# A change to a kernel

A Trainium2 kernel in Tile for eight cores. Each change is traced through the code before it is run; then its result is given, and at the end why.

## The reference

~~~python
import numpy as np
import jax
import jax.numpy as jnp
def _softmax(x, axis=-1):
    return jax.nn.softmax(x, axis=axis)
def _gelu(x):
    return jax.nn.gelu(x, approximate=True)
def _silu(x):
    return jax.nn.silu(x)
def _sigmoid(x):
    return jax.nn.sigmoid(x)
def _layernorm(x, axis=-1, eps=1e-05):
    m = jnp.mean(x, axis=axis, keepdims=True)
    v = jnp.var(x, axis=axis, keepdims=True)
    return (x - m) / jnp.sqrt(v + eps)
def _scatter_add(tgt, idx, src, axis=0):
    return tgt.at[idx].add(src)
def _segment_sum(src, seg, n):
    return jax.ops.segment_sum(src, seg, n)
kernel_name = 'mk_adaln_d1_jaxref_r8_f7d8bc'
def setup_float32(seed: int=0):
    np.random.seed(seed)
    _w = jnp.asarray
    def _L0_attn_setup():
        import jax, jax.numpy as jnp
        import numpy as np
        DECAY = 0.9
        key = jax.random.key(0)
        ks = jax.random.split(key, 8)
        B, L, d_model = (4, 256, 128)
        d_state = 16
        d_inner = 2 * d_model
        x = jax.random.normal(ks[0], (B, L, d_model), dtype=jnp.float32)
        Win = jax.random.normal(ks[1], (d_model, d_inner), dtype=jnp.float32) / np.sqrt(d_model)
        bin_ = jnp.zeros((d_inner,), dtype=jnp.float32)
        Bp = jax.random.normal(ks[2], (d_inner, d_state), dtype=jnp.float32) * 0.01
        Cp = jax.random.normal(ks[3], (d_state, d_inner), dtype=jnp.float32) * 0.01
        Dp = jnp.ones((d_inner,), dtype=jnp.float32)
        Wout = jax.random.normal(ks[4], (d_inner, d_model), dtype=jnp.float32) / np.sqrt(d_inner)
        bout = jnp.zeros((d_model,), dtype=jnp.float32)
        return {'x': x, 'Win': Win, 'bin_': bin_, 'Bp': Bp, 'Cp': Cp, 'Dp': Dp, 'Wout': Wout, 'bout': bout}
    _L0_attn_in = _L0_attn_setup()
    def _L0_ffn_setup():
        import jax, jax.numpy as jnp
        import numpy as np
        E = 8
        K = 2
        D = 128
        F = 512
        EPS = 1e-05
        def _layernorm(h, g, b):
            mu = h.mean(axis=-1, keepdims=True)
            var = ((h - mu) ** 2).mean(axis=-1, keepdims=True)
            return (h - mu) * jax.lax.rsqrt(var + EPS) * g[:, None, :] + b[:, None, :]
        key = jax.random.key(0)
        ks = jax.random.split(key, 8)
        B, S = (2, 256)
        x = jax.random.normal(ks[0], (B, S, D), dtype=jnp.float32)
        Wr = jax.random.normal(ks[1], (D, E), dtype=jnp.float32) / np.sqrt(D)
        br = jnp.zeros((E,), dtype=jnp.float32)
        W1 = jax.random.normal(ks[2], (E, D, F), dtype=jnp.float32) / np.sqrt(D)
        b1 = jnp.zeros((E, F), dtype=jnp.float32)
        g1 = jnp.ones((E, F), dtype=jnp.float32)
        be1 = jnp.zeros((E, F), dtype=jnp.float32)
        W2 = jax.random.normal(ks[3], (E, F, D), dtype=jnp.float32) / np.sqrt(F)
        b2 = jnp.zeros((E, D), dtype=jnp.float32)
        g2 = jnp.ones((E, D), dtype=jnp.float32)
        be2 = jnp.zeros((E, D), dtype=jnp.float32)
        return {'x': x, 'Wr': Wr, 'br': br, 'W1': W1, 'b1': b1, 'g1': g1, 'be1': be1, 'W2': W2, 'b2': b2, 'g2': g2, 'be2': be2}
    _L0_ffn_in = _L0_ffn_setup()
    _L0_c = _w((lambda *s: np.random.randn(*s).astype(np.float32) * 0.05)(16, 128))
    _L0_wmod = _w((lambda *s: np.random.randn(*s).astype(np.float32) * 0.05)(128, 6 * 128) * 128 ** (-0.5))
    _d = {'L0_attn_x': _L0_attn_in['x'], 'L0_attn_Win': _L0_attn_in['Win'], 'L0_attn_bin_': _L0_attn_in['bin_'], 'L0_attn_Bp': _L0_attn_in['Bp'], 'L0_attn_Cp': _L0_attn_in['Cp'], 'L0_attn_Dp': _L0_attn_in['Dp'], 'L0_attn_Wout': _L0_attn_in['Wout'], 'L0_attn_bout': _L0_attn_in['bout'], 'L0_ffn_Wr': _L0_ffn_in['Wr'], 'L0_ffn_br': _L0_ffn_in['br'], 'L0_ffn_W1': _L0_ffn_in['W1'], 'L0_ffn_b1': _L0_ffn_in['b1'], 'L0_ffn_g1': _L0_ffn_in['g1'], 'L0_ffn_be1': _L0_ffn_in['be1'], 'L0_ffn_W2': _L0_ffn_in['W2'], 'L0_ffn_b2': _L0_ffn_in['b2'], 'L0_ffn_g2': _L0_ffn_in['g2'], 'L0_ffn_be2': _L0_ffn_in['be2'], 'L0_c': _L0_c, 'L0_wmod': _L0_wmod}
    _x0 = _d['L0_attn_x']
    _d['L0_attn_x'] = jax.random.normal(jax.random.fold_in(jax.random.key(0), 1), (16, 512, 128), dtype=_x0.dtype)
    del _x0
    return _d
def reference_float32(L0_attn_x, L0_attn_Win, L0_attn_bin_, L0_attn_Bp, L0_attn_Cp, L0_attn_Dp, L0_attn_Wout, L0_attn_bout, L0_ffn_Wr, L0_ffn_br, L0_ffn_W1, L0_ffn_b1, L0_ffn_g1, L0_ffn_be1, L0_ffn_W2, L0_ffn_b2, L0_ffn_g2, L0_ffn_be2, L0_c, L0_wmod):
    def _L0_attn_ref(x, Win, bin_, Bp, Cp, Dp, Wout, bout):
        import jax, jax.numpy as jnp
        import numpy as np
        DECAY = 0.9
        B, L, _ = x.shape
        d_inner, d_state = Bp.shape
        xi = jax.nn.silu(x @ Win + bin_)
        xt_seq = jnp.swapaxes(xi, 0, 1)
        def step(h, xt):
            h = h * DECAY + xt[:, :, None] * Bp[None, :, :]
            y = jnp.einsum('bij,ji->bi', h, Cp) + Dp * xt
            return (h, y)
        h0 = jnp.zeros((B, d_inner, d_state), dtype=x.dtype)
        _, ys = jax.lax.scan(step, h0, xt_seq)
        y = jnp.swapaxes(ys, 0, 1)
        return y @ Wout + bout
    def _L0_ffn_ref(x, Wr, br, W1, b1, g1, be1, W2, b2, g2, be2):
        import jax, jax.numpy as jnp
        import numpy as np
        E = 8
        K = 2
        D = 128
        F = 512
        EPS = 1e-05
        def _layernorm(h, g, b):
            mu = h.mean(axis=-1, keepdims=True)
            var = ((h - mu) ** 2).mean(axis=-1, keepdims=True)
            return (h - mu) * jax.lax.rsqrt(var + EPS) * g[:, None, :] + b[:, None, :]
        B, S, _ = x.shape
        xt = x.reshape(-1, D)
        logits = xt @ Wr + br
        p = jax.nn.softmax(logits, axis=-1)
        probs, idx = jax.lax.top_k(p, K)
        probs = probs / probs.sum(axis=-1, keepdims=True)
        h = jnp.einsum('td,edf->etf', xt, W1) + b1[:, None, :]
        h = _layernorm(jax.nn.relu(h), g1, be1)
        y = jnp.einsum('etf,efd->etd', h, W2) + b2[:, None, :]
        y = _layernorm(jax.nn.relu(y), g2, be2)
        gate = (jax.nn.one_hot(idx, E, dtype=x.dtype) * probs[..., None]).sum(axis=1)
        out = jnp.einsum('te,etd->td', gate, y)
        return out.reshape(B, S, D)
    x = L0_attn_x
    mod = (_silu(L0_c) @ L0_wmod).reshape(L0_c.shape[0], 6, 1, -1)
    sa, ca, ga, sb, cb, gb = (mod[:, 0], mod[:, 1], mod[:, 2], mod[:, 3], mod[:, 4], mod[:, 5])
    ga = (2 * (ga >= 0) - 1) * jnp.maximum(jnp.abs(ga), 0.25)
    gb = (2 * (gb >= 0) - 1) * jnp.maximum(jnp.abs(gb), 0.25)
    h = _layernorm(x, axis=-1) * (1 + ca) + sa
    x = x + ga * _L0_attn_ref(h, L0_attn_Win, L0_attn_bin_, L0_attn_Bp, L0_attn_Cp, L0_attn_Dp, L0_attn_Wout, L0_attn_bout)
    h = _layernorm(x, axis=-1) * (1 + cb) + sb
    x = x + gb * _L0_ffn_ref(h, L0_ffn_Wr, L0_ffn_br, L0_ffn_W1, L0_ffn_b1, L0_ffn_g1, L0_ffn_be1, L0_ffn_W2, L0_ffn_b2, L0_ffn_g2, L0_ffn_be2)
    return x
_drawn_inputs = setup_float32
def setup_float32(seed=0):
    import zlib
    import numpy as np
    out = dict(_drawn_inputs(seed))
    spreads = {'L0_attn_bin_': (0.0, 0.301),
     'L0_attn_Dp': (1.0, 0.2),
     'L0_attn_bout': (0.0, 0.1),
     'L0_ffn_br': (0.0, 0.1),
     'L0_ffn_b1': (0.0, 0.3),
     'L0_ffn_g1': (1.0, 0.2),
     'L0_ffn_be1': (0.0, 0.363),
     'L0_ffn_b2': (0.0, 0.376),
     'L0_ffn_g2': (1.0, 0.2),
     'L0_ffn_be2': (0.0, 0.451)}
    factors = {'L0_attn_Bp': 8.0, 'L0_attn_Cp': 8.0}
    for name, (base, spread) in spreads.items():
        noise = np.random.default_rng([zlib.crc32(name.encode()), seed]).standard_normal(out[name].shape)
        drawn = base * np.exp(spread * noise) if base else spread * noise
        out[name] = jnp.asarray(drawn.astype(out[name].dtype))
    for name, factor in factors.items():
        out[name] = (out[name] * factor).astype(out[name].dtype)
    return out
def setup_inputs():
    return {k: jnp.asarray(v).astype(jnp.bfloat16) for k, v in setup_float32(0).items()}
def reference(**inputs):
    out = reference_float32(**{k: v.astype(jnp.float32) for k, v in inputs.items()})
    return jax.tree.map(lambda v: v.astype(jnp.bfloat16), out)
~~~

## The kernel

This version passes the check below. Parts that the changes do not touch are left out, as marked.

~~~python
from concourse import mybir
import concourse.bass as bass
from concourse.libnrt import PhysicalAddress, get_dma_mask_from_physical
ACT = mybir.ActivationFunctionType
ALU = mybir.AluOpType
AX = mybir.AxisListType
ET = mybir.EngineType
BF = mybir.dt.bfloat16
F32 = mybir.dt.float32
U32 = mybir.dt.uint32
EPS = 1e-5
def input_shard_spec():
    cores = ("core_a", "core_b", "hbm")
    return {"L0_attn_x": (cores, None, None), "L0_c": (cores, None)}
def wait(n):
    for _ in range(n):
        yield
def pump(g, n=1):
    for _ in range(n):
        next(g, None)
def kernel(tc, ins, outs):
    nc = tc.nc
    out = outs[0]
    x = ins["L0_attn_x"]
    with (
        nc.allow_non_contiguous_dma(reason="small parameter vectors"),
# ... lines 27 to 39 stand in the diff
        rows1 = cp.tile([4, 128], BF, name="rows1")
# ... lines 41 to 44 left out
        bp = cp.tile([128, 2, 16], BF, name="bp")
# ... lines 46 to 69 stand in the diff
        nc.scalar.dma_start(out=rows0[:], in_=ins["L0_c"][:, :])
        nc.sync.dma_start(out=x_sb[:, 1], in_=xv[:, 1])
        nc.scalar.dma_start(out=wmod[:], in_=ins["L0_wmod"][:, :])
        nc.gpsimd.dma_start(out=cpt[:], in_=ins["L0_attn_Cp"][:, :])
        nc.gpsimd.dma_start(out=bp[:], in_=ins["L0_attn_Bp"].rearrange("(j p) s -> p j s", p=128))
# ... lines 75 to 91 stand in the diff
        ldw1(2, 2)
        ldw2(4, 2)
# ... lines 94 to 102 stand in the diff
        gab = cp.tile([128, 2, 2, 128], F32, name="gab")
        gat = cp.tile([128, 2, 2, 128], BF, name="gat")
        wws = cp.tile([128, 2, 2, 128], BF, name="wws")
        pvf = cp.tile([128, 2, 2], F32, name="pvf")
# ... lines 107 to 116 stand in the diff
            g = gsrc[i][:, b * 128 : b * 128 + 128]
            nc.vector.tensor_scalar(sgn[:, i, b], g, 0.0, 0.5, ALU.is_ge, ALU.subtract)
            nc.vector.scalar_tensor_tensor(gab[:, i, b], sgn[:, i, b], 4.0, g, ALU.mult, ALU.mult)
            nc.vector.scalar_tensor_tensor(gat[:, i, b], gab[:, i, b], 0.5, sgn[:, i, b], ALU.max, ALU.mult)
# ... lines 121 to 127 stand in the diff
            yield
            nc.vector.tensor_tensor(rem[:], sil[:], sp[:, 0], ALU.subtract)
            nc.vector.tensor_copy(sp[:, 1], rem[:])
            nc.vector.tensor_tensor(sp[:, 2], rem[:], sp[:, 1], ALU.subtract)
# ... lines 132 to 138 stand in the diff
            gmm(0)
            nc.vector.tensor_tensor(bc[:], bp[:], ct2[:, 0:32].rearrange("p (j s) -> p j s", j=2), ALU.mult)
            nc.vector.tensor_reduce(wsc[:], bc[:], AX.X, ALU.add)
            nc.scalar.copy(pvf[:].rearrange("p a j -> p (a j)"), ct2[:, 32:36])
            for i in range(2):
                sc = wsc[:] if i == 0 else pvf[:, 1]
                nc.gpsimd.tensor_tensor(wws[:, i], wout[:], sc.unsqueeze(2).broadcast_to([128, 2, 128]), ALU.mult)
            yield
            m_v = mg[:, 0, 0:8].rearrange("p (i b) -> p i b", b=2)
            nc.vector.tensor_copy(mod[:, 0::2], m_v[:, 0::2])
            nc.vector.tensor_scalar(mod[:, 1::2], m_v[:, 1::2], 1.0, None, ALU.add)
# ... lines 150 to 161 stand in the diff
                    nc.tensor.matmul(
# ... lines 163 to 165 left out
                        start=k == 0,
# ... lines 167 to 178 stand in the diff
                    nc.scalar.activation(w2g[:, e, c, 0:128], w2[:, e, c], ACT.Copy, scale=vecf[:, 1, e, c : c + 1])
# ... lines 180 to 197 stand in the diff
            ve = wp.tile([128, 8], F32, name="ve")
            nc.vector.tensor_scalar(ve[:, :n], var_ap, EPS, None, ALU.add)
            nc.gpsimd.tensor_tensor(out_ap, ve[:, :n], nhalf[:, :n], ALU.pow)
        def ln_gen(src, xsrc, dst, b, name, i, gaps, cpy=None):
            mv = wp.tile([128, 4, 2], F32, name=name + "mv")
            st = wp.tile([128, 4, 6], F32, name=name + "st")
            for t in range(4):
                nc.vector.bn_stats(st[:, t], src[:, t])
            for t in range(4):
                nc.vector.bn_aggr(mv[:, t], st[:, t])
            rs = wp.tile([128, 4], F32, name=name + "rs")
            rsqrt(rs[:], mv[:, :, 1], 4)
            if cpy is not None:
                nc.scalar.copy(cpy[:], src)
            yield from wait(gaps[0])
            xn = wp.tile([128, 4, 128], BF, name=name + "xn")
            on_act = b == 1 and i == 0
            if on_act:
                nmr = wp.tile([128, 4], F32, name=name + "nmr")
                nc.vector.scalar_tensor_tensor(nmr[:], mv[:, :, 0], -1.0, rs[:], ALU.mult, ALU.mult)
            for t in range(4):
                if on_act:
                    nc.scalar.activation(xn[:, t], xsrc[:, t], ACT.Identity, bias=nmr[:, t : t + 1], scale=rs[:, t : t + 1])
# ... lines 221 to 227 stand in the diff
            if b == 0:
                nc.vector.tensor_scalar(dst[:], tp[:], mod[:, 2 * i + 1, b : b + 1], mod[:, 2 * i, b : b + 1], ALU.mult, ALU.add)
            else:
                nc.scalar.activation(dst[:], tp[:], ACT.Identity, bias=mod[:, 2 * i, b : b + 1], scale=mod[:, 2 * i + 1, b : b + 1])
        def phase1(b, R):
            hT = wp.tile([128, 512], BF, name="hT")
            yield from ln_gen(x_sb[:, b], x_sb[:, b], hT, b, "l1", 0, (1, 1, 1))
            yield
            xi = wp.tile([128, 2, 512], BF, name="xi")
            for j in range(2):
                u = zt(name="u")
# ... lines 239 to 252 stand in the diff
            yield
            z1 = wp.tile([128, 512], BF, name="z1")
            nc.vector.tensor_tensor_scan(z1[:], dec[:], si[:], 0.0, ALU.mult, ALU.add)
            yield
            z1v = z1[:].rearrange("d (p t) -> d t p", t=4)
# ... lines 258 to 274 stand in the diff
            mx = wp.tile([128, 4, 8], F32, name="mx")
            mi = wp.tile([128, 4, 8], U32, name="mi")
            for t in range(4):
# ... lines 278 to 283 stand in the diff
            nc.vector.tensor_tensor(df[:], mx[:, :, 0], mx[:, :, 1], ALU.subtract)
            ab = wp.tile([128, 2, 4], F32, name="ab")
            nc.vector.tensor_tensor(ab[:, 0], ix[:, :, 0], ix[:, :, 1], ALU.min)
            nc.vector.tensor_tensor(ab[:, 1], ix[:, :, 0], ix[:, :, 1], ALU.max)
            sw = wp.tile([128, 4], F32, name="sw")
            nc.vector.tensor_tensor(sw[:], ix[:, :, 0], ix[:, :, 1], ALU.is_lt)
            oh = wp.tile([128, 2, 4, 8], F32, name="oh")
            nc.vector.tensor_tensor(
                oh[:].rearrange("p k t e -> p (k t) e"),
                ab[:].rearrange("p k t -> p (k t)").unsqueeze(2).broadcast_to([128, 8, 8]),
                iota8[:].unsqueeze(1).broadcast_to([128, 8, 8]),
                ALU.is_equal,
            )
            nc.vector.scalar_tensor_tensor(df[:], sw[:], 0.5, df[:], ALU.subtract, ALU.mult)
# ... lines 298 to 327 stand in the diff
                H["h"] = hp.tile([128, 4, 512], BF, name="h")
                H["hs"] = hp.tile([128, 4, 512], BF, name="hs")
            h, hs = H["h"], H["hs"]
            z = zt(name="zf")
            nc.tensor.matmul(z[:], w1[:, e, c * 128 : c * 128 + 128], R["x2T"][:], start=True, stop=True)
            nc.scalar.activation(h[:, c], z[:], ACT.Relu, bias=vecf[:, 0, e, c : c + 1])
            n = hs_split[b]
            if c < n:
                nc.gpsimd.tensor_tensor(hs[:, c], h[:, c], h[:, c], ALU.mult)
            if c == 3:
                nc.vector.tensor_tensor(hs[:, n:4], h[:, n:4], h[:, n:4], ALU.mult)
# ... lines 339 to 345 left out
        def mm2s(H, t):
            o = (t % 2) * 130
            for c in range(4):
                nc.tensor.matmul(H["Q"][:, t // 2, o + 129 : o + 130], H["hs"][:, c, t * 128 : t * 128 + 128], ones[:, 0:1], start=c == 0, stop=c == 3)
        def select(e, H, R, k):
            if e == 0 and k == 0:
                R["S"] = wp.tile([128, 2, 4, 130], F32, name="S")
            S = R["S"]
            Qv = H["Q"][:, :, 0:260].rearrange("p a (b f) -> p a b f", b=2)
            Sv = S[:, k].rearrange("p (a b) f -> p a b f", a=2)
            if e == k:
                nc.vector.tensor_copy(Sv, Qv)
            elif e - k in range(1, 7):
# ... lines 359 to 427 stand in the diff
        pump(A)
        pump(A)
# ... lines 430 to 435 stand in the diff
        nc.gpsimd.memset(w2g[:, :, :, 128:130], 1.0)
        scale_w2(0, nc.gpsimd)
        pump(A)
        pump(B)
        pump(A)
        pump(A)
        pump(B)
        pump(A)
        scale_w2(1, nc.gpsimd)
        pump(B)
        pump(B)
        pump(M)
        pump(A)
        pump(A)
        scale_w2(2, nc.gpsimd)
        pump(A)
        pump(B)
# ... lines 453 to 482 stand in the diff
                    select(steps[s - 1][1], Hs[s - 1], Rs[steps[s - 1][0]], k)
            if b == 1 and e == 0:
# ... lines 485 to 491 stand in the diff
                mm2(e, Hs[s], t)
                if t >= 2:
                    mm2s(Hs[s], 2 * t - 4)
                    mm2s(Hs[s], 2 * t - 3)
                pump(bg[b], 1)
                if L1 is not None:
# ... lines 498 to 506 stand in the diff
            for arm in tc.SwitchCoreId([ET.Pool, ET.SP, ET.Activation], n=128):
# ... lines 508 to 511 left out
                dst = peers[0]
                dpa = PhysicalAddress.from_phys(dst, node_id=arm.node_id_4)
# ... lines 514 to 519 left out
                else:
                    mask = get_dma_mask_from_physical(pa.phys, dst)
                    for b in range(2):
                        cc.remote_dma(every[:, b, rank], mine[:, b], remote_sem=cc.sems[b], pid=dpa.pnc, routing_id=dpa.rid, dma_engine_mask=mask)
~~~

## The check

Each version is built for the chip and then run in the instruction-level simulator with its race detector on. The run must end, and the outputs must be finite and agree with the reference within bounds. A version can fail by a data race, a semaphore race, a deadlock, NaN or inf, wrong values, a read of memory that it has not written, or a refusal by the build. The simulator fills memory that was never written with NaN and refuses most reads of bytes that still belong to an earlier tile. Tile gives a tile its slot at its first write; tiles of one tag take their slots in the order in which the code first writes them, while other ready work may be reordered; a deadlock over slots is found when the kernel is built.

## Change 1, to the kernel above

~~~diff
--- before.py
+++ after.py
@@ -27,13 +27,15 @@
         tc.sbuf_pool(name="const", bufs=1) as cp,
         tc.sbuf_pool(name="work", bufs=2) as wp,
         tc.sbuf_pool(name="hp", bufs=3) as hp,
-        tc.psum_pool(name="psz", bufs=3) as pz,
-        tc.psum_pool(name="pst", bufs=1) as pt,
+        tc.psum_pool(name="psz", bufs=2) as pz,
+        tc.psum_pool(name="pst", bufs=2) as pt,
         tc.psum_pool(name="psq", bufs=2) as pq,
         tc.manual_schedule(engines={ET.PE, ET.DVE, ET.Activation, ET.Pool, ET.SP}),
     ):
         def zt(name="z", dt=F32):
             return pz.tile([128, 512], dt, name=name, tag="z")
+        def tt_(name="T", dt=F32):
+            return pt.tile([128, 512], dt, name=name, tag="T")
         x_sb = cp.tile([128, 2, 4, 128], BF, name="x_sb")
         xv = x.rearrange("b (p t) d -> p b t d", t=4)
         rows0 = cp.tile([2, 128], BF, name="rows0")
@@ -46,24 +48,27 @@
         cpt = cp.tile([16, 256], BF, name="cpt")
         bout = cp.tile([1, 128], BF, name="bout")
         wr = cp.tile([128, 8], BF, name="wr")
-        br = cp.tile([1, 8], BF, name="br")
+        br = cp.tile([128, 8], BF, name="br")
+        erow = cp.tile([128, 128], BF, name="erow")
         w1 = cp.tile([128, 8, 512], BF, name="w1")
         w2 = cp.tile([128, 8, 4, 128], BF, name="w2")
-        ebv = cp.tile([8, 2, 128], BF, name="ebv")
-        eb2 = cp.tile([16, 128], BF, name="eb2")
+        ebt = cp.tile([128, 128], BF, name="ebt")
+        b2p = cp.tile([128, 128], BF, name="b2p")
+        selb = cp.tile([128, 128], BF, name="selb")
         ident = cp.tile([128, 128], BF, name="ident")
-        ones = cp.tile([128, 512], BF, name="ones")
+        ones = cp.tile([128, 1], BF, name="ones")
         dec = cp.tile([128, 512], F32, name="dec")
         iota8 = cp.tile([128, 8], F32, name="iota8")
         nhalf = cp.tile([128, 8], F32, name="nhalf")
         w2g = cp.tile([128, 8, 4, 130], BF, name="w2g")
-        gbd = cp.tile([128, 4, 8, 16], BF, name="gbd")
+        gbd = cp.tile([128, 4, 8, 128], BF, name="gbd")
         def ldw1(e0, n):
             nc.sync.dma_start(out=w1[:, e0 : e0 + n], in_=ins["L0_ffn_W1"][e0 : e0 + n].rearrange("e d f -> d e f"))
         def ldw2(e0, n):
             nc.sync.dma_start(
                 out=w2[:, e0 : e0 + n], in_=ins["L0_ffn_W2"][e0 : e0 + n].rearrange("e (c p) d -> p e c d", c=4)
             )
+        zero = lambda t, names: nc.gpsimd.memset(t[:].rearrange(f"p {names} -> p ({names})").bitcast(F32) if " " in names else t[:].bitcast(F32), 0.0)
         nc.gpsimd.memset(ident[:], 1.0)
         nc.gpsimd.affine_select(out=ident[:], in_=ident[:], pattern=[[-1, 128]], compare_op=ALU.is_equal, fill=0.0, base=0, channel_multiplier=1)
         nc.sync.dma_start(out=x_sb[:, 0], in_=xv[:, 0])
@@ -75,17 +80,21 @@
         nc.gpsimd.dma_start(out=rows1[0:2], in_=ins["L0_attn_bin_"].rearrange("(j p) -> j p", p=128))
         nc.sync.dma_start(out=win[:], in_=ins["L0_attn_Win"][:, :])
         nc.sync.dma_start(out=rows1[2:4], in_=ins["L0_attn_Dp"].rearrange("(j p) -> j p", p=128))
+        zero(br, "e")
+        zero(b2p, "d")
+        zero(ebt, "d")
         nc.sync.dma_start(out=wout[:], in_=ins["L0_attn_Wout"].rearrange("(j p) d -> p j d", p=128))
         nc.vector.memset(nhalf[:], -0.5)
         nc.vector.memset(ones[:], 1.0)
         nc.vector.memset(dec[:], 0.9)
+        nc.vector.memset(gbd[:, 0:2].rearrange("p c e m -> p (c e m)").bitcast(F32), 0.0)
         nc.sync.dma_start(out=bout[:], in_=ins["L0_attn_bout"].rearrange("(a d) -> a d", a=1))
         for i, n in enumerate(("L0_ffn_b1", "L0_ffn_g1", "L0_ffn_be1")):
             nc.sync.dma_start(out=rows2[32 * i : 32 * i + 32], in_=ins[n].rearrange("e (c p) -> (e c) p", p=128))
         ldw2(0, 1)
         ldw1(0, 1)
         nc.sync.dma_start(out=wr[:], in_=ins["L0_ffn_Wr"][:, :])
-        nc.sync.dma_start(out=br[:], in_=ins["L0_ffn_br"].rearrange("(a d) -> a d", a=1))
+        nc.sync.dma_start(out=br[0:1], in_=ins["L0_ffn_br"].rearrange("(a d) -> a d", a=1))
         ldw2(1, 1)
         ldw1(1, 1)
         ldw2(2, 2)
@@ -94,9 +103,9 @@
         ldw2(6, 2)
         ldw1(4, 2)
         ldw1(6, 2)
-        for i, n in enumerate(("L0_ffn_g2", "L0_ffn_be2")):
-            nc.sync.dma_start(out=ebv[:, i], in_=ins[n][:, :])
-        nc.sync.dma_start(out=eb2[8:16], in_=ins["L0_ffn_b2"][:, :])
+        nc.sync.dma_start(out=b2p[0:8], in_=ins["L0_ffn_b2"][:, :])
+        for r0, n in ((0, "g2"), (8, "be2"), (32, "be2"), (64, "g2"), (96, "g2")):
+            nc.sync.dma_start(out=ebt[r0 : r0 + 8], in_=ins["L0_ffn_" + n][:, :])
         sil = cp.tile([128, 2], F32, name="sil")
         mod = cp.tile([128, 4, 2], F32, name="mod")
         sgn = cp.tile([128, 2, 2, 128], F32, name="sgn")
@@ -107,10 +116,10 @@
         bc = cp.tile([128, 2, 16], F32, name="bc")
         wsc = cp.tile([128, 2], F32, name="wsc")
         wsk = cp.tile([128, 2, 2, 2, 128], BF, name="wsk")
-        gbo = cp.tile([1, 2, 128], BF, name="gbo")
+        gbo = cp.tile([128, 2, 128], BF, name="gbo")
         vecf = cp.tile([128, 3, 8, 4], F32, name="vecf")
-        tmp = cp.tile([16, 128], BF, name="tmp")
-        tab = cp.tile([8, 2, 512], BF, name="tab")
+        tab0 = cp.tile([128, 640], BF, name="tab0")
+        tab1 = cp.tile([128, 896], BF, name="tab1")
         mg = pq.tile([128, 2, 512], F32, name="mg", tag="Q")
         gsrc = {}
         def clampgate(i, b):
@@ -121,7 +130,7 @@
         sp = cp.tile([128, 3, 2], BF, name="sp")
         rem = cp.tile([128, 2], F32, name="rem")
         def mod_gen():
-            ct = zt("ct", BF)
+            ct = tt_("ct", BF)
             nc.tensor.transpose(ct[:, 0:2], rows0[:], ident[0:2, 0:2])
             nc.scalar.activation(sil[:], ct[:, 0:2], ACT.Silu)
             nc.scalar.activation(sp[:, 0], ct[:, 0:2], ACT.Silu)
@@ -132,7 +141,7 @@
             for i, j in enumerate((0, 1, 3, 4)):
                 for k in range(3):
                     nc.tensor.matmul(mg[:, 0, 2 * i : 2 * i + 2], wmod[:, j * 128 : j * 128 + 128], sp[:, k], start=k == 0, stop=k == 2)
-            ct2 = zt("ct2", BF)
+            ct2 = tt_("ct2", BF)
             for j in range(2):
                 nc.tensor.transpose(ct2[:, j * 16 : j * 16 + 16], cpt[:, j * 128 : j * 128 + 128], ident[0:16, 0:16])
             nc.tensor.transpose(ct2[:, 32:36], rows1[:], ident[0:4, 0:4])
@@ -150,12 +159,12 @@
             yield
             for b in range(2):
                 clampgate(0, b)
-                nc.gpsimd.tensor_tensor(gbo[:, b], bout[:], gat[0:1, 0, b], ALU.mult)
+                nc.gpsimd.tensor_tensor(gbo[0:1, b], bout[:], gat[0:1, 0, b], ALU.mult)
                 nc.vector.tensor_tensor(wsk[:, b].rearrange("p i j d -> p (i j) d"), wws[:].rearrange("p i j d -> p (i j) d"), gat[:, 0, b].unsqueeze(1).broadcast_to([128, 4, 128]), ALU.mult)
                 yield
         def gmm(i):
             j = (2, 5)[i]
-            g = mg[:, 1, 0:256] if i == 0 else pt.tile([128, 512], F32, name="gb_ps", tag="T")[:, 0:256]
+            g = mg[:, 1, 0:256] if i == 0 else tt_("gb_ps")[:, 0:256]
             gsrc[i] = g
             for b in range(2):
                 for k in range(3):
@@ -167,12 +176,15 @@
                         stop=k == 2,
                     )
         def prep_vec():
-            vp = pt.tile([128, 512], BF, name="vp", tag="T")
+            vp = tt_("vp", BF)
             nc.tensor.transpose(vp[:, 0:96], rows2[:], ident[0:96, 0:96])
             nc.scalar.copy(vecf[:].rearrange("p i e c -> p (i e c)"), vp[:, 0:96])
-            for i in range(2):
-                dg = gbd[:].rearrange("p c e m -> p c (e m)")[:, :, 8 * i : 8 * i + 120 : 17]
-                nc.gpsimd.tensor_copy(dg, vecf[:, 1 + i].rearrange("p e c -> p c e"))
+        def prep_diag():
+            gv = gbd[:].rearrange("p c e m -> p c (e m)")
+            for r0, i in ((0, 1), (8, 2), (32, 1), (40, 2), (64, 1), (96, 1)):
+                nc.gpsimd.tensor_copy(gv[:, :, r0 : r0 + 904 : 129], vecf[:, i].rearrange("p e c -> p c e"))
+            for r0 in (8, 40):
+                nc.gpsimd.affine_select(out=selb[:, r0 : r0 + 8], in_=selb[:, r0 : r0 + 8], pattern=[[-1, 8]], compare_op=ALU.not_equal, fill=1.0, base=0, channel_multiplier=1)
         def scale_w2(e, eng):
             if eng == "act":
                 for c in range(4):
@@ -180,18 +192,28 @@
             else:
                 eng.tensor_tensor(w2g[:, e, :, 0:128], w2[:, e], vecf[:, 1, e].unsqueeze(2).broadcast_to([128, 4, 128]), ALU.mult)
         def tables_gen():
-            tp = pt.tile([128, 512], F32, name="tp_tab", tag="T")
+            tp = tt_("tp_tab")
             for e in range(8):
                 for c in range(4):
-                    nc.tensor.matmul(tp[0:16, 0:128], gbd[:, c, e], w2[:, e, c], start=e == 0 and c == 0, stop=e == 7 and c == 3)
+                    nc.tensor.matmul(tp[:, 0:128], gbd[:, c, e], w2[:, e, c], start=e == 0 and c == 0, stop=False)
                 yield
-            for b in range(2):
-                nc.vector.tensor_copy(tab[:, b, 0:128], tp[0:8, 0:128])
-            nc.vector.tensor_tensor(tmp[:], tp[0:16, 0:128], eb2[:], ALU.add)
-            for b in range(2):
-                nc.sync.dma_start(out=tab[:, b, 128:256], in_=tmp[8:16])
-                nc.gpsimd.tensor_tensor(tab[:, b, 256:384], ebv[:, 0], gat[0:8, 1, b], ALU.mult)
-                nc.gpsimd.tensor_tensor(tab[:, b, 384:512], ebv[:, 1], gat[0:8, 1, b], ALU.mult)
+            nc.tensor.matmul(tp[:, 0:128], selb[:], b2p[:], start=False, stop=True)
+            yield from wait(2)
+            nc.vector.tensor_copy(tab0[0:16, 0:128], tp[0:16, 0:128])
+            nc.vector.tensor_copy(tab0[32:48, 128:256], tp[32:48, 0:128])
+            nc.vector.tensor_copy(tab1[64:72, 256:384], tp[64:72, 0:128])
+            nc.vector.tensor_copy(tab1[96:104, 512:640], tp[96:104, 0:128])
+            nc.sync.dma_start(out=tab1[64:72, 384:512], in_=tab0[8:16, 0:128])
+            nc.sync.dma_start(out=tab1[96:104, 640:768], in_=tab0[8:16, 0:128])
+            for dst, r0, n, b in (
+                (tab0[64:72, 256:384], 64, 8, 0),
+                (tab0[96:104, 384:512], 96, 8, 0),
+                (tab0[0:16, 512:640], 0, 16, 0),
+                (tab1[64:72, 0:128], 64, 8, 1),
+                (tab1[96:104, 128:256], 96, 8, 1),
+                (tab1[32:40, 768:896], 32, 8, 1),
+            ):
+                nc.gpsimd.tensor_tensor(dst, ebt[r0 : r0 + n], gat[r0 : r0 + n, 1, b], ALU.mult)
         mine = cp.tile([128, 2, 4, 128], BF, name="mine")
         every = cp.tile([128, 2, 8, 4, 128], BF, name="every")
         def rsqrt(out_ap, var_ap, n):
@@ -221,7 +243,7 @@
                 else:
                     nc.vector.tensor_scalar(xn[:, t], xsrc[:, t], mv[:, t, 0:1], rs[:, t : t + 1], ALU.subtract, ALU.mult)
             yield from wait(gaps[1])
-            tp = zt(name=name + "tp", dt=BF)
+            tp = tt_(name + "tp", BF)
             for t in range(4):
                 nc.tensor.transpose(tp[:, t * 128 : t * 128 + 128], xn[:, t], ident[:])
             yield from wait(gaps[2])
@@ -239,14 +261,14 @@
                 nc.tensor.matmul(u[:], win[:, j * 128 : j * 128 + 128], hT[:], start=True, stop=True)
                 nc.scalar.activation(xi[:, j], u[:], ACT.Silu, bias=pvf[:, 0, j : j + 1])
             yield
-            si = zt(name="si")
+            si = tt_("si")
             siv = si[:].rearrange("d (p t) -> d p t", t=4)
             for j in range(2):
                 nc.tensor.matmul(siv, wsk[:, b, 0, j], xi[:, j].rearrange("i (t p) -> i p t", t=4), start=j == 0, stop=j == 1)
             xpt = pq.tile([128, 2, 512], F32, name="xp", tag="Q")
             xp = xpt[:, 0]
             nc.tensor.matmul(xp, ident[:], x_sb[:, b].rearrange("p t d -> p (t d)"), start=True, stop=False)
-            nc.tensor.matmul(xp.rearrange("p (t d) -> p t d", t=4), ones[0:1, 0:128], gbo[:, b].unsqueeze(1).broadcast_to([1, 4, 128]), start=False, stop=False)
+            nc.tensor.matmul(xp.rearrange("p (t d) -> p t d", t=4), erow[:], gbo[:, b].unsqueeze(1).broadcast_to([128, 4, 128]), start=False, stop=False)
             for t in range(4):
                 for j in range(2):
                     nc.tensor.matmul(xp[:, t * 128 : t * 128 + 128], xi[:, j, t * 128 : t * 128 + 128], wsk[:, b, 1, j], start=False, stop=False)
@@ -258,17 +280,18 @@
             for t in range(4):
                 nc.tensor.matmul(xp[:, t * 128 : t * 128 + 128], z1v[:, t], ident[:], start=False, stop=t == 3)
             yield
-            x1 = wp.tile([128, 4, 128], F32, name="x1")
+            x1 = cp.tile([128, 4, 128], F32 if b else BF, name=f"x1_{b}")
             x2T = wp.tile([128, 512], BF, name="x2T")
             R.update(x1=x1, x2T=x2T)
-            yield from ln_gen(xp.rearrange("p (t d) -> p t d", t=4), x1, x2T, b, "l2", 1, (4, 3, 1) if b else (1, 1, 1), x1)
+            xp3 = xp.rearrange("p (t d) -> p t d", t=4)
+            yield from ln_gen(xp3, xp3, x2T, b, "l2", 1, (4, 4, 1) if b else (1, 1, 1), x1)
             yield from wait(2 if b else 1)
-            lg = zt(name="lg")
+            lg = tt_("lg")
             for t in range(4):
                 nc.tensor.matmul(lg[:, t * 8 : t * 8 + 8], x2T[:, t * 128 : t * 128 + 128], wr[:], start=True, stop=False)
-                nc.tensor.matmul(lg[:, t * 8 : t * 8 + 8], ones[0:1, 0:128], br[:], start=False, stop=True)
+                nc.tensor.matmul(lg[:, t * 8 : t * 8 + 8], erow[:], br[:], start=False, stop=True)
             R["lg"] = lg
-        def routing(b, R):
+        def routing(b, R, g=0):
             lg = R["lg"]
             ls = wp.tile([128, 4, 8], F32, name="ls")
             nc.vector.tensor_copy(ls[:].rearrange("p t e -> p (t e)"), lg[:, 0:32])
@@ -278,6 +301,7 @@
                 nc.vector.max(mx[:, t], ls[:, t])
             for t in range(4):
                 nc.vector.max_index(mi[:, t], mx[:, t], ls[:, t])
+            yield from wait(g)
             ix = wp.tile([128, 4, 2], F32, name="ix")
             nc.vector.tensor_copy(ix[:], mi[:, :, 0:2])
             df = wp.tile([128, 4], F32, name="df")
@@ -298,30 +322,30 @@
             gt = wp.tile([128, 2, 4], F32, name="gt")
             nc.scalar.activation(gt[:, 0], df[:], ACT.Tanh)
             R.update(oh=oh, gt=gt)
-        def gates_gen(R):
+            yield from wait(g)
+        ohs = [cp.tile([128, 4, 128], BF, name=f"ohs{b}") for b in range(2)]
+        ohsT = [cp.tile([128, 4, 128], BF, name=f"ohsT{b}") for b in range(2)]
+        ohg = cp.tile([128, 4, 128], BF, name="ohg")
+        ohgT = cp.tile([128, 4, 128], BF, name="ohgT")
+        def scaled_onehot(dst, oh, vals):
+            nc.vector.tensor_tensor(dst, oh, vals.unsqueeze(2).broadcast_to(list(oh.shape)), ALU.mult)
+        def gates(b, R):
             oh, gt = R["oh"], R["gt"]
             nc.vector.tensor_scalar(gt[:, 1], gt[:, 0], -0.5, 0.5, ALU.mult, ALU.add)
             nc.vector.tensor_scalar(gt[:, 0], gt[:, 0], 0.5, 0.5, ALU.mult, ALU.add)
-            ohb = wp.tile([128, 3, 4, 8], BF, name="ohb")
-            nc.vector.tensor_copy(ohb[:, 0:2], oh[:])
+            for k in range(2):
+                nc.vector.tensor_copy(ohs[b][:, :, 64 + 32 * k : 72 + 32 * k], oh[:, k])
             gm2 = wp.tile([128, 2, 4, 8], F32, name="gm2")
-            nc.vector.tensor_tensor(
-                gm2[:].rearrange("p k t e -> p (k t) e"),
-                oh[:].rearrange("p k t e -> p (k t) e"),
-                gt[:].rearrange("p k t -> p (k t)").unsqueeze(2).broadcast_to([128, 8, 8]),
-                ALU.mult,
-            )
-            nc.vector.tensor_tensor(ohb[:, 2], gm2[:, 0], gm2[:, 1], ALU.add)
-            yield from wait(2)
-            ohT = wp.tile([8, 3, 512], BF, name="ohT")
-            R["ohT"] = ohT
-            for k in range(3):
-                o_ps = pt.tile([128, 512], BF, name="o_ps", tag="T")
-                for t in range(4):
-                    nc.tensor.transpose(o_ps[0:8, t * 128 : t * 128 + 128], ohb[:, k, t], ident[:])
-                yield
-                nc.scalar.copy(ohT[:, k], o_ps[0:8, :])
-                yield from wait(2)
+            for k in range(2):
+                scaled_onehot(gm2[:, k], oh[:, k], gt[:, k])
+            gdst = ohg[:, :, 8:16] if b == 0 else ohs[1][:, :, 32:40]
+            nc.vector.tensor_tensor(gdst, gm2[:, 0], gm2[:, 1], ALU.add)
+        def transp(src, dst, gaps):
+            o = tt_("o_ps", BF)
+            for t in range(4):
+                nc.tensor.transpose(o[:, t * 128 : t * 128 + 128], src[:, t], ident[:])
+            yield from wait(gaps)
+            nc.scalar.copy(dst[:].rearrange("p t m -> p (t m)"), o[:])
         hs_split = (2, 2)
         def mm1(b, e, R, H, c):
             if c == 0:
@@ -359,69 +383,148 @@
                 ohu = R["oh"][:].bitcast(U32)
                 mask = ohu[:, k, :, e].rearrange("p (a b) -> p a b", a=2).unsqueeze(3).broadcast_to([128, 2, 2, 130])
                 nc.vector.copy_predicated(Sv, mask, Qv)
-        def ttile():
-            return pt.tile([128, 512], F32, name="T", tag="T")
-        def ln2_gen(b, R, ttile, sl):
-            S, ohT, gt = R["S"], R["ohT"], R["gt"]
-            nm = wp.tile([128, 2, 4], F32, name="nm")
-            m2 = wp.tile([128, 2, 4], F32, name="m2")
-            va = wp.tile([128, 2, 4], F32, name="va")
-            rs = wp.tile([128, 2, 4], F32, name="rs")
+        def ffn_stats(S, k0, nk, name):
+            ks = slice(k0, k0 + nk)
+            nm = wp.tile([128, nk, 4], F32, name=name + "nm")
+            ve = wp.tile([128, nk, 4], F32, name=name + "ve")
+            rs = wp.tile([128, nk, 4], F32, name=name + "rs")
+            nc.vector.tensor_scalar(nm[:], S[:, ks, :, 128], -1.0 / 512, None, ALU.mult)
+            nc.vector.tensor_tensor(ve[:], nm[:], nm[:], ALU.mult)
+            nc.vector.scalar_tensor_tensor(ve[:], S[:, ks, :, 129], 1.0 / 512, ve[:], ALU.mult, ALU.subtract)
+            nc.vector.tensor_scalar(ve[:], ve[:], EPS, None, ALU.add)
+            nc.gpsimd.tensor_tensor(rs[:], ve[:], nhalf[:, : 4 * nk].rearrange("p (k t) -> p k t", k=nk), ALU.pow)
+            return nm, ve, rs
+        def out_stats(s1, s2, name, n):
+            mm = wp.tile([128, n], F32, name=name + "mm")
+            vb = wp.tile([128, n], F32, name=name + "vb")
+            rs2 = wp.tile([128, n], F32, name=name + "rs2")
+            nc.vector.tensor_scalar(mm[:], s1, 1.0 / 128, None, ALU.mult)
+            nc.vector.tensor_tensor(vb[:], mm[:], mm[:], ALU.mult)
+            nc.vector.scalar_tensor_tensor(vb[:], s2, 1.0 / 128, vb[:], ALU.mult, ALU.subtract)
+            nc.vector.tensor_scalar(vb[:], vb[:], EPS, None, ALU.add)
+            nc.gpsimd.tensor_tensor(rs2[:], vb[:], nhalf[:, :n], ALU.pow)
+            return mm, rs2
+        def ln2_first(R):
+            S, oh, gt = R["S"], R["oh"], R["gt"]
+            nm, ve, rs = ffn_stats(S, 0, 2, "f")
+            for k in range(2):
+                scaled_onehot(ohs[0][:, :, 32 * k : 32 * k + 8], oh[:, k], nm[:, k])
+            yield from wait(3)
+            sd = wp.tile([128, 2, 4], F32, name="sd")
+            nc.vector.tensor_tensor(sd[:], ve[:], rs[:], ALU.mult)
+            for k in range(2):
+                scaled_onehot(ohs[0][:, :, 32 * k + 8 : 32 * k + 16], oh[:, k], sd[:, k])
+            yield from wait(3)
+            yield from transp(ohs[0], ohsT[0], 1)
+            yield from wait(3)
             r = wp.tile([128, 2, 4, 128], BF, name="r")
-            st2 = wp.tile([128, 2, 2, 4], F32, name="st2")
+            mv = wp.tile([128, 2, 4, 2], F32, name="mvr")
+            for th in range(2):
+                V = tt_("V")
+                for tt in range(2):
+                    nc.tensor.matmul(V[:, tt * 256 : tt * 256 + 256], ohsT[0][:, th * 2 + tt], tab0[:, 0:256], start=True, stop=True)
+                yield
+                for tt in range(2):
+                    t = th * 2 + tt
+                    v = wp.tile([128, 2, 128], F32, name="v")
+                    nc.vector.tensor_tensor(v[:], V[:, tt * 256 : tt * 256 + 256].rearrange("p (k d) -> p k d", k=2), S[:, :, t, 0:128], ALU.add)
+                    for k in range(2):
+                        nc.scalar.activation(r[:, k, t], v[:, k], ACT.Relu, scale=rs[:, k, t : t + 1])
+                    yield from wait(2)
+                    for k in range(2):
+                        st = wp.tile([128, 6], F32, name="rst")
+                        nc.vector.bn_stats(st[:], r[:, k, t])
+                        nc.vector.bn_aggr(mv[:, k, t], st[:])
+                    yield
+            vb = wp.tile([128, 2, 4], F32, name="vb0")
+            rs2 = wp.tile([128, 2, 4], F32, name="rs20")
+            nc.vector.tensor_scalar(vb[:], mv[:, :, :, 1], EPS, None, ALU.add)
+            nc.gpsimd.tensor_tensor(rs2[:], vb[:], nhalf[:].rearrange("p (k t) -> p k t", k=2), ALU.pow)
+            yield from wait(3)
+            al = wp.tile([128, 2, 4], F32, name="al0")
+            c1 = wp.tile([128, 2, 4], F32, name="c1")
+            nc.vector.tensor_tensor(al[:], rs2[:], gt[:], ALU.mult)
+            nc.vector.scalar_tensor_tensor(c1[:], al[:], -1.0, mv[:, :, :, 0], ALU.mult, ALU.mult)
+            c2 = wp.tile([128, 2, 4, 8], F32, name="c2")
             for k in range(2):
-                nc.vector.tensor_scalar(nm[:, k], S[:, k, :, 128], -1.0 / 512, None, ALU.mult)
-                nc.vector.tensor_tensor(m2[:, k], nm[:, k], nm[:, k], ALU.mult)
-                nc.vector.scalar_tensor_tensor(va[:, k], S[:, k, :, 129], 1.0 / 512, m2[:, k], ALU.mult, ALU.subtract)
-                rsqrt(rs[:, k], va[:, k], 4)
+                scaled_onehot(c2[:, k], oh[:, k], c1[:, k])
+            nc.vector.tensor_tensor(ohg[:, :, 0:8], c2[:, 0], c2[:, 1], ALU.add)
+            w = wp.tile([128, 2, 4, 128], BF, name="w0")
+            for th in range(2):
+                G = tt_("G")
+                for tt in range(2):
+                    nc.tensor.matmul(G[:, tt * 256 : tt * 256 + 256], ohsT[0][:, th * 2 + tt], tab0[:, 256:512], start=True, stop=True)
+                yield
+                for tt in range(2):
+                    t = th * 2 + tt
+                    for k in range(2):
+                        nc.vector.scalar_tensor_tensor(w[:, k, t], G[:, tt * 256 + k * 128 : tt * 256 + k * 128 + 128], al[:, k, t : t + 1], r[:, k, t], ALU.mult, ALU.mult)
+                    yield
+            yield from wait(1)
+            yield from transp(ohg, ohgT, 1)
+            yield from wait(3)
+            P = tt_("P")
+            nc.tensor.matmul(P[:], ident[:], R["x1"][:].rearrange("p t d -> p (t d)"), start=True, stop=False)
+            for k in range(2):
+                nc.tensor.matmul(P[:], ident[:], w[:, k].rearrange("p t d -> p (t d)"), start=False, stop=False)
+            for t in range(4):
+                nc.tensor.matmul(P[:, t * 128 : t * 128 + 128], ohgT[:, t], tab0[:, 512:640], start=False, stop=t == 3)
+            yield
+            nc.scalar.copy(mine[:, 0].rearrange("p t d -> p (t d)"), P[:])
+        def ln2_last(R, k, Rk):
+            S, gt = R["S"], R["gt"]
+            oT = ohsT[1]
+            nm, ve, rs = ffn_stats(S, k, 1, f"g{k}")
+            r = wp.tile([128, 4, 128], BF, name=f"r{k}")
+            st2 = wp.tile([128, 2, 4], F32, name=f"st{k}")
+            if k == 0:
+                yield
+            for th in range(2):
+                T1 = tt_("T1")
+                for tt in range(2):
+                    nc.tensor.matmul(T1[:, tt * 256 : tt * 256 + 256], oT[:, th * 2 + tt], tab1[:, 256 + 256 * k : 512 + 256 * k], start=True, stop=True)
+                for tt in range(2):
+                    t = th * 2 + tt
+                    v = wp.tile([128, 128], F32, name="v")
+                    nc.vector.scalar_tensor_tensor(v[:], T1[:, tt * 256 : tt * 256 + 128], nm[:, 0, t : t + 1], S[:, k, t, 0:128], ALU.mult, ALU.add)
+                    v2 = wp.tile([128, 128], F32, name="v2")
+                    nc.vector.scalar_tensor_tensor(v2[:], v[:], rs[:, 0, t : t + 1], T1[:, tt * 256 + 128 : tt * 256 + 256], ALU.mult, ALU.add)
+                    nc.scalar.activation(r[:, t], v2[:], ACT.Relu, accum_out=st2[:, 0, t : t + 1])
+                    scr = wp.tile([128, 128], BF, name="scr")
+                    nc.scalar.activation(scr[:], r[:, t], ACT.Square, accum_out=st2[:, 1, t : t + 1])
                 if k == 0:
-                    yield from wait(sl)
+                    yield
+            mm, rs2 = out_stats(st2[:, 0], st2[:, 1], f"h{k}", 4)
+            Rk[k] = (r, mm, rs2)
+        def ln2_final(R, Rk):
+            gt = R["gt"]
+            al = wp.tile([128, 2, 4], F32, name="al1")
+            accs = wp.tile([128, 4, 128], F32, name="accs")
+            for k in range(2):
+                r, mm, rs2 = Rk[k]
+                nc.vector.tensor_tensor(al[:, k], rs2[:], gt[:, k], ALU.mult)
                 for th in range(2):
-                    T1 = ttile()[:].rearrange("p (a d) -> p a d", a=2)
+                    T2 = tt_("T2")
                     for tt in range(2):
                         t = th * 2 + tt
-                        nc.tensor.matmul(T1[:, tt], ohT[:, k, t * 128 : t * 128 + 128], tab[:, b, 0:256], start=True, stop=True)
-                    yield from wait(sl)
+                        nc.tensor.matmul(T2[:, tt * 256 : tt * 256 + 128], ohsT[1][:, t], tab1[:, 128 * k : 128 * k + 128], start=True, stop=True)
+                        if k == 0:
+                            nc.tensor.matmul(T2[:, tt * 256 + 128 : tt * 256 + 256], ohsT[1][:, t], tab1[:, 768:896], start=True, stop=True)
                     for tt in range(2):
                         t = th * 2 + tt
-                        v = wp.tile([128, 128], F32, name="v")
-                        nc.vector.scalar_tensor_tensor(v[:], T1[:, tt, 0:128], nm[:, k, t : t + 1], S[:, k, t, 0:128], ALU.mult, ALU.add)
-                        v2 = wp.tile([128, 128], F32, name="v2")
-                        nc.vector.scalar_tensor_tensor(v2[:], v[:], rs[:, k, t : t + 1], T1[:, tt, 128:256], ALU.mult, ALU.add)
-                        nc.scalar.activation(r[:, k, t], v2[:], ACT.Relu, accum_out=st2[:, 0, k, t : t + 1])
-                        scr = wp.tile([128, 128], BF, name="scr")
-                        nc.scalar.activation(scr[:], r[:, k, t], ACT.Square, accum_out=st2[:, 1, k, t : t + 1])
-                        yield from wait(sl)
-            mm = wp.tile([128, 8], F32, name="mm")
-            mq = wp.tile([128, 8], F32, name="mq")
-            vb = wp.tile([128, 8], F32, name="vb")
-            rs2 = wp.tile([128, 8], F32, name="rs2")
-            al = wp.tile([128, 8], F32, name="al")
-            nc.vector.tensor_scalar(mm[:], st2[:, 0].rearrange("p k t -> p (k t)"), 1.0 / 128, None, ALU.mult)
-            nc.vector.tensor_tensor(mq[:], mm[:], mm[:], ALU.mult)
-            nc.vector.scalar_tensor_tensor(vb[:], st2[:, 1].rearrange("p k t -> p (k t)"), 1.0 / 128, mq[:], ALU.mult, ALU.subtract)
-            rsqrt(rs2[:], vb[:], 8)
-            yield from wait(2 * sl)
-            nc.vector.tensor_tensor(al[:], rs2[:], gt[:].rearrange("p k t -> p (k t)"), ALU.mult)
-            for t in range(4):
-                T2 = ttile()
-                ts = slice(t * 128, t * 128 + 128)
-                nc.tensor.matmul(T2[:, 0:128], ohT[:, 0, ts], tab[:, b, 256:384], start=True, stop=True)
-                nc.tensor.matmul(T2[:, 128:256], ohT[:, 1, ts], tab[:, b, 256:384], start=True, stop=True)
-                nc.tensor.matmul(T2[:, 256:384], ohT[:, 2, ts], tab[:, b, 384:512], start=True, stop=True)
-                yield from wait(sl)
-                acc = wp.tile([128, 128], F32, name="acc")
-                nc.vector.tensor_tensor(acc[:], R["x1"][:, t], T2[:, 256:384], ALU.add)
-                w = wp.tile([128, 2, 128], F32, name="w")
-                for k in range(2):
-                    u = k * 4 + t
-                    nc.vector.scalar_tensor_tensor(w[:, k], r[:, k, t], mm[:, u : u + 1], T2[:, k * 128 : k * 128 + 128], ALU.subtract, ALU.mult)
-                yield from wait(sl)
-                nc.vector.scalar_tensor_tensor(acc[:], w[:, 0], al[:, t : t + 1], acc[:], ALU.mult, ALU.add)
-                nc.vector.scalar_tensor_tensor(mine[:, b, t], w[:, 1], al[:, 4 + t : 5 + t], acc[:], ALU.mult, ALU.add)
+                        w = wp.tile([128, 128], F32, name="w")
+                        nc.vector.scalar_tensor_tensor(w[:], r[:, t], mm[:, t : t + 1], T2[:, tt * 256 : tt * 256 + 128], ALU.subtract, ALU.mult)
+                        if k == 0:
+                            nc.vector.tensor_tensor(accs[:, t], R["x1"][:, t], T2[:, tt * 256 + 128 : tt * 256 + 256], ALU.add)
+                        dst = mine[:, 1, t] if k else accs[:, t]
+                        nc.vector.scalar_tensor_tensor(dst, w[:], al[:, k, t : t + 1], accs[:, t], ALU.mult, ALU.add)
+                if k == 0:
+                    yield
         Rs = [{}, {}]
         A, B, M, T = phase1(0, Rs[0]), phase1(1, Rs[1]), mod_gen(), tables_gen()
-        nc.gpsimd.memset(gbd[:], 0.0)
+        zero(gbo, "b d")
+        zero(erow, "d")
+        nc.gpsimd.memset(erow[0:1], 1.0)
         pump(A)
         pump(M)
         pump(M)
@@ -430,6 +533,8 @@
         pump(M)
         pump(A)
         pump(A)
+        zero(selb, "d")
+        nc.gpsimd.memset(gbd[:, 2:4].rearrange("p c e m -> p (c e m)").bitcast(F32), 0.0)
         pump(M)
         prep_vec()
         pump(B)
@@ -453,30 +558,30 @@
         steps = [(b, e) for b in range(2) for e in range(8)]
         Hs = [{} for _ in steps]
         nc.gpsimd.iota(iota8[:], pattern=[[1, 8]], base=0, channel_multiplier=0, allow_small_or_imprecise_dtypes=True)
-        nc.gpsimd.memset(eb2[0:8], 0.0)
-        for c in range(3):
+        for c in range(2):
             mm1(0, 0, Rs[0], Hs[0], c)
         pump(A)
         pump(B)
-        routing(0, Rs[0])
-        mm1(0, 0, Rs[0], Hs[0], 3)
-        pump(B)
+        for _ in routing(0, Rs[0]):
+            pass
+        for c in range(2, 4):
+            mm1(0, 0, Rs[0], Hs[0], c)
         def bg0():
             yield from B
             yield from wait(2)
-            routing(1, Rs[1])
+            yield from routing(1, Rs[1], 1)
+            gates(0, Rs[0])
             gmm(1)
             yield from wait(2)
             clampgate(1, 0)
+            gates(1, Rs[1])
+            yield from wait(1)
             clampgate(1, 1)
-            yield
             yield from T
-            yield from gates_gen(Rs[0])
-            yield from gates_gen(Rs[1])
-        def bg1():
-            yield from ln2_gen(0, Rs[0], ttile, 1)
+            yield from transp(ohs[1], ohsT[1], 2)
+        Rk = {}
+        bg = [bg0(), ln2_first(Rs[0])]
         L1 = None
-        bg = [bg0(), bg1()]
         for s, (b, e) in enumerate(steps):
             if s > 0:
                 for k in range(2):
@@ -485,7 +590,7 @@
                 pump(bg[0], 100)
             if b == 1 and e == 7:
                 pump(bg[1], 100)
-                L1 = ln2_gen(1, Rs[1], ttile, 1)
+                L1 = ln2_last(Rs[1], 0, Rk)
             for t in range(4):
                 if s + 1 < len(steps):
                     mm1(*steps[s + 1], Rs[steps[s + 1][0]], Hs[s + 1], t)
@@ -498,9 +603,16 @@
                     pump(L1, 1)
             if b == 0 and e + 3 < 8:
                 scale_w2(e + 3, nc.gpsimd)
-        for k in range(2):
-            select(7, Hs[15], Rs[1], k)
+            if s == 0:
+                prep_diag()
+            if s == 1:
+                for t, n in ((tab0, "d"), (tab1, "d"), (ohs[0], "t d"), (ohs[1], "t d"), (ohg, "t d")):
+                    zero(t, n)
+        select(7, Hs[15], Rs[1], 1)
         pump(L1, 100)
+        F = ln2_final(Rs[1], Rk)
+        pump(ln2_last(Rs[1], 1, Rk), 100)
+        pump(F, 100)
         ov = out.rearrange("(r b) (p t) d -> p b r t d", b=2, t=4)
         nc.vector.tensor_copy(every[:, :, 0], mine[:])
         with tc.collective(replica_groups=[list(range(8))], shared_outs=[every[:]], sems=2) as cc:
~~~

### Trace

1. Hunks in diff order:
- Pools: psz 3→2, pst 1→2; psq stays at 2. New `tt_` allocates tag "T".
- Const tiles: `br`, `gbo` and `gbd` widened; `erow`, `ebt`, `b2p`, `selb`, `tab0`, `tab1` added; `ones` cut to one column; helper `zero`.
- Load section: memsets of `br`, `b2p`, `ebt` and half of `gbd`; DMAs into row ranges.
- `mod_gen`, `gmm`, `prep_vec`, `ln_gen`, `si` and `lg` move to tag T.
- `prep_diag` and `tables_gen` are rewritten.
- `phase1`: rank-1 matmuls become K=128; `x1` goes to const (bf16 for b=0); the second layernorm reads PSUM `xp3`, gaps (4,4,1).
- `routing` becomes a generator; `gates` and `transp` replace `gates_gen`.
- `ln2_gen` is split into `ln2_first`, `ln2_last` and `ln2_final`.
- Driver: one `pump(B)` removed, zeroing placed after s==0 and s==1, the last select only for k=1.

2. PSUM banks: psz 2, pst 2, psq 2×2 = 8 banks of 2 KiB, exactly the eight the Trainium skill gives in its PSUM page. A bf16 [128,512] tile takes 1 KiB, padded to one bank. SBUF growth is about 7 KiB for `gbd` and a few KiB of tables; no sum is needed.

3. Does every K=128 matmul read written bytes? `erow` is zeroed, then `erow[0:1]` gets 1.0; `gbo` is zeroed before the first pump, then `gbo[0:1, b]` is written; `br` is zeroed before its DMA to row 0. Rows 1..127 therefore contribute 0, so bias and gate rows arrive once. `b2p` rows 8..127 and the unloaded rows of `ebt` are zero too. Closed by `zero(...)`.

4. `prep_diag`: slice `r0 : r0 + 904 : 129` gives r0+129e for e=0..7, last r0+903, at most 999 of 1024. This is column r0+e of block e. `selb[:, r0:r0+8]` gets 1.0 where p==j. Hence `tp` rows 0–7, 32–39, 64–71 and 96–103 hold column sums of g1·W2, and rows 8–15 and 40–47 hold be1·W2+b2. The first `gbd` half is cleared by DVE and the second by Pool, both traced before the diagonals. Start is only at e=0,c=0, and the `selb` matmul has stop.

5. Pump counts. `phase1` yields 3+1+1+1+1+1 = 8 before the second layernorm. A then has 3+1, total 12; the driver pumps A 1+2+2+1+2+1+2+1+1 = 13 times, so `lg` exists before `routing(0)`. B has 8+9+2 = 19 and gets 1+2+2+1+1 = 7 before the loop. bg0 pumps 1..12 reach yield 19 and pump 13 writes `lg`. Pump 15 starts routing, 17 runs `gates(0)` and `gmm(1)`, 19 runs `clampgate(1,0)` and `gates(1)`, 20 runs `clampgate(1,1)` and T's first block, 27 its last, 28 `selb`, 30 the copies and transposes, 32 the final copy. There are 32 pumps for b=0, and s==8 also drains bg0.

6. Could the late zeroing erase data? It comes after s==1, that is, after pump 8. `gates(0)` writes `ohs[0]` and `ohg` at 17, `ohs[1]` is written at 19, and the tables at 30. `prep_diag` after pump 4 precedes T at 20. Nothing is erased.

7. Tag T, two slots, code order: ct, ct2, l1tp(A), vp, si(A), l1tp(B), l2tp(A), si(B), lg(A), l2tp(B), lg(B), gb_ps, tp_tab, o_ps. Each tile's last reader against the first write two later: l1tp(A) is read at A4 and si(A) starts at A6; si(A) is read at A7 and l2tp(A) starts at A11; l1tp(B) is read at B4 and si(B) starts at B6; si(B) is read at B7 and l2tp(B) starts at pump 10. lg(B) is read at 15 and tp_tab starts at 20; gb_ps is last read at 20 and o_ps starts at 30. Later V, G, P, T1 and T2 tiles are consumed before the next but one. No cycle.

8. Tag Q is the sharper place. B's `xp` is the third Q tile; step 1's Q is the fifth. `ln_gen` now reads `xsrc=xp3` at pump 6 (stats at 2, gaps yield at 2–5), inside s=1,t=1, while step 1's first `mm2` is issued at s=1,t=0. Is this a cycle? The reader is DVE `tensor_scalar`, since `on_act` needs i==0. It needs stats and Pool `pow` from pump 2. DVE work before it is `select` of step 0 and hs of step 1, both fed by PE work issued in s=0. Between the two points only `mm1` c=0,1 runs, whose square is on Pool. Even if PE stalls there, DVE proceeds and releases `xp`'s slot. The tile allocation line lies in 339–345, left out; no printed line closes a cycle.

9. Formula for b=0: `ohs[0]` columns 0–7 carry nm, 8–15 carry sd, 32–47 likewise; `tab0[:,0:256]` has data only in rows 0–15 and 32–47. V = nm·G + sd·b; adding S and scaling by rs gives the norm output, since ve·rs·rs = 1. G uses rows 64 and 96. P sums x1, w, −al·mean·g2 and gate·be2 from rows 0–15, and `ebt` rows 0–15 hold g2 then be2.

10. For b=1: `tab1` row 64 feeds k=0, row 96 feeds k=1, row 32 (be2) meets the summed gates at `ohs[1]` 32:40. Columns 256+256k match. The old acc formula is kept.

11. Last select: for e=7,k=0, e−k=7 is not in range(1,7), so the dropped call was empty. S[:,0] is complete after step 14, selected at the start of s=15, where `ln2_last(...,0,...)` begins. Rk[1] is set before F is pumped.

12. Operand legality: each DVE op has at most one PSUM tensor input (V with S, T1 with S or v, G with r). Pool reads only SBUF; its inputs share starts 0/32/64/96. DMAs from `tab0[8:16]` start at row 8, allowed for DMA. PSUM banks read by both DVE and ACT (`xp`) are ordered by Tile. Consecutive start groups in one bank finish one by one, which the Trainium skill's PSUM page allows, since first_mm clears bits and not data.

13. The riskiest access is the later PSUM read of `xp3`; it closes because `nc.vector.tensor_scalar(xn...)` depends on nothing behind step 1's `mm2`. bf16 `x1`, nm and sd add only bf16-size rounding. The forecast is a pass, with remaining doubt on slot handling.

Verdict before the run: it passes the check (chance of passing: 77 in 100).

### Result

The version passed the check.

## Why change 1 passed

A near version gave wrong values:

~~~text
AssertionError: relative error 2.055354e-01 > 2e-2
assert 0.20553541842384737 < 0.02
~~~

From that version to this one:

~~~diff
--- before.py
+++ after.py
@@ -69,4 +69,5 @@
                 out=w2[:, e0 : e0 + n], in_=ins["L0_ffn_W2"][e0 : e0 + n].rearrange("e (c p) d -> p e c d", c=4)
             )
+        zero = lambda t, names: nc.gpsimd.memset(t[:].rearrange(f"p {names} -> p ({names})").bitcast(F32) if " " in names else t[:].bitcast(F32), 0.0)
         nc.gpsimd.memset(ident[:], 1.0)
         nc.gpsimd.affine_select(out=ident[:], in_=ident[:], pattern=[[-1, 128]], compare_op=ALU.is_equal, fill=0.0, base=0, channel_multiplier=1)
@@ -80,4 +81,7 @@
         nc.sync.dma_start(out=win[:], in_=ins["L0_attn_Win"][:, :])
         nc.sync.dma_start(out=rows1[2:4], in_=ins["L0_attn_Dp"].rearrange("(j p) -> j p", p=128))
+        zero(br, "e")
+        zero(b2p, "d")
+        zero(ebt, "d")
         nc.sync.dma_start(out=wout[:], in_=ins["L0_attn_Wout"].rearrange("(j p) d -> p j d", p=128))
         nc.vector.memset(nhalf[:], -0.5)
@@ -519,5 +523,4 @@
         Rs = [{}, {}]
         A, B, M, T = phase1(0, Rs[0]), phase1(1, Rs[1]), mod_gen(), tables_gen()
-        zero = lambda t, names: nc.gpsimd.memset(t[:].rearrange(f"p {names} -> p ({names})").bitcast(F32) if " " in names else t[:].bitcast(F32), 0.0)
         zero(gbo, "b d")
         zero(erow, "d")
@@ -531,8 +534,5 @@
         pump(A)
         pump(A)
-        zero(br, "e")
         zero(selb, "d")
-        zero(b2p, "d")
-        zero(ebt, "d")
         nc.gpsimd.memset(gbd[:, 2:4].rearrange("p c e m -> p (c e m)").bitcast(F32), 0.0)
         pump(M)
~~~

The padded operands could most easily break in the order of clear and load. `br`, `b2p` and `ebt` are 128-partition tiles of which only some rows come from DRAM. The other rows of `br` and `b2p` must at least be finite, since a matmul reads them against the zero rows of `erow` and `selb`; the other rows of `ebt` are not read. The passing version writes `zero(br, "e")`, `zero(b2p, "d")` and `zero(ebt, "d")` ahead of `out=br[0:1]`, `out=b2p[0:8]` and `out=ebt[r0 : r0 + 8]`. Each clear covers the whole tile, so each load overlaps it; Tile tracks that write-after-write and keeps code order. The loaded rows therefore survive.

The near version wrote the same three clears during the pumps, after all those loads. Tile then ordered clear after load just as faithfully, so no race was reported: only finite wrong values, `2.055354e-01 > 2e-2`. The loss follows from the code. `ebt` all zero makes every product `ebt[r0 : r0 + n]` times `gat` zero, so the g2 and be2 tables vanish and with them the whole FFN term; `br` and `b2p` are lost as well. That accounts for a large finite error, though the message names no tile. The moved `zero` lambda only makes the name available earlier.

The rule, that overlapping writes keep the order in which the code writes them, comes from Tile's dependency tracking; the differing lines confirm it.

On a chip. No chip run of this version is shown, and a pass in the simulator leaves that open.

The trace in hindsight. The forecast was right. Step 3 bears on the deciding place, but only partly: it states the order for `br` ("zeroed before its DMA to row 0"), while for `b2p` and `ebt` it checks that the unloaded rows are zero and not that the loaded rows outlive the clear. Step 6 asks about late zeroing, yet only for the tables and one-hot tiles.

Step 1 is false in two details: the `gmm` and `prep_vec` tiles do not move to tag T, as the earlier version already gave them `tag="T"`, and after s==0 the driver runs `prep_diag()`, while the zeroing comes only after s==1. Neither detail is used later.

Step 8 is false in "Between the two points only `mm1` c=0,1 runs": each trip issues `mm1` before `mm2`, so `mm1` c=1 and the t=1 `mm2` lie between. Its conclusion stands, as DVE needs neither. Step 8 rests on the left-out allocation of `H["Q"]`; the pass settles that doubt and the slot doubt of step 13 for the build and simulator.

To carry over. When a one-row or few-row operand is widened to a zero-padded tile, check for each tile that the full clear is written before every partial load; Tile keeps either order, and the wrong one erases the data without a race.
